# A change to a kernel

A Trainium2 kernel in raw Bass. Each change is traced through the code before it is run; then its result is given, and at the end why.

## The inputs

From the reference program:

~~~python
kernel_name = 'mk_gnn_resnorm_d4_gnn_r32_1283e8'
~~~

The reference program's inputs, by name, type and shape:

~~~text
x: float32 [50000, 128]
src: int32 [25000]
dst: int32 [25000]
edge_attr_16: float32 [25000, 16]
edge_type_8: int32 [25000]
edge_weight: float32 [25000]
edge_weight1: float32 [25000, 1]
L0_gnn_Wl0: float32 [128, 128]
L0_gnn_bl0: float32 [128]
L0_gnn_Wr0: float32 [128, 128]
L0_gnn_Wl1: float32 [128, 128]
L0_gnn_bl1: float32 [128]
L0_gnn_Wr1: float32 [128, 128]
L0_gnn_Wl2: float32 [128, 128]
L0_gnn_bl2: float32 [128]
L0_gnn_Wr2: float32 [128, 128]
L1_gnn_bond_W: float32 [16, 128]
L1_gnn_bond_b: float32 [128]
L1_gnn_eps: float32 [1]
L1_gnn_W1: float32 [128, 256]
L1_gnn_b1: float32 [256]
L1_gnn_W2: float32 [256, 128]
L1_gnn_b2: float32 [128]
L2_gnn_t: float32 [128]
L2_gnn_W1: float32 [128, 128]
L2_gnn_b1: float32 [128]
L2_gnn_g1: float32 [128]
L2_gnn_be1: float32 [128]
L2_gnn_W2: float32 [128, 128]
L2_gnn_b2: float32 [128]
L2_gnn_g2: float32 [128]
L2_gnn_be2: float32 [128]
L2_gnn_Wt: float32 [128, 128]
L2_gnn_bt: float32 [128]
L3_gnn_W1: float32 [8, 128, 128]
L3_gnn_loop_w1: float32 [128, 128]
L3_gnn_b1: float32 [128]
L3_gnn_W2: float32 [8, 128, 128]
L3_gnn_loop_w2: float32 [128, 128]
L3_gnn_b2: float32 [128]
~~~

## The kernel

This version passes the check below. Parts that the changes do not touch are left out, as marked.

~~~python
from contextlib import ExitStack
import concourse.bass as bass
from concourse import mybir
F32 = mybir.dt.float32
F16 = mybir.dt.float16
I32 = mybir.dt.int32
U16 = mybir.dt.uint16
ALU = mybir.AluOpType
ACT = mybir.ActivationFunctionType
AX = mybir.AxisListType
P = 128
N, E, D = 50000, 25000, 128
TILES = -(-E // P)
LAST = E - (TILES - 1) * P
BATCH = 7
BATCHES = TILES // BATCH
RING = 4
HALF = 512
PAIR = 2 * HALF
ROWS = HALF // P
LW = 2
WORD = 1 << 16
NPAIR = -(-N // PAIR)
NHALF = 2 * NPAIR
BLOCKS = PAIR // P
TOP = N - PAIR
EVERY = 3
GROUP = 2
MORE = 2
AHEAD = RING - 1
REL = 8
LATER = 2
DE = 16
HT = TILES // 2
# ... lines 35 to 40 stand in the diff
    def __init__(self, kind, layer, source, out, res=None, relu=False, norm=False):
        self.kind, self.layer, self.source, self.out = kind, layer, source, out
        self.res, self.relu, self.norm = res, relu, norm
class Counted:
    def __init__(self, semaphore, base):
        self.semaphore, self.base = semaphore, base
class StepSemaphores:
    PAIRS = ("loaded", "put", "feature_stored", "residual", "scaled_stored", "dinv_loaded")
# ... lines 49 to 55 stand in the diff
            totals[name] += total * used
            return at
        def pair(name, total, used=True):
            return [one(f"{name}{a}", total, used) for a in range(2)]
        rows, last, gin, gcn, two = part == 0, part >= 2, part == 3, part >= 4, part == 5
        self.loaded, self.stored = pair("loaded", 16 * NPAIR), pair("put", 16 * NPAIR)
        self.batch_in = one("taken", 0 if rel else BATCHES + gin)
        self.hi_done = one("high", (1 + rel) * BATCHES)
        self.lo_done = one("low", (1 + rel) * BATCHES)
        self.every_ready = one("every", NHALF)
        self.out_done = one("out", NHALF)
        self.feature_done = one("feature", NHALF)
        self.rows_done = one("rows", NHALF)
        self.rows_copied = one("rows_copied", NHALF)
        self.turned = one("turned", NHALF, rows or two)
        self.turn_copied = one("turn_copied", NHALF, rows or two)
        self.agg_done = one("agg", NHALF, rows and not rel)
        self.feature_stored = pair("feature_stored", 16 * NPAIR, not last or two)
        self.scaled_stored = pair("scaled_stored", 16 * NPAIR, gin)
        self.scaled = one("scaled", NPAIR, gin or part == 4)
        self.dinv_loaded = pair("dinv_loaded", 16 * NPAIR, gcn)
        self.gain_step, self.gained = one("gain_step", NPAIR, gcn), one("gained", NPAIR, gcn)
        self.bn2, self.var2, self.std2 = one("bn2", NPAIR, two), one("var2", NPAIR, two), one("std2", NPAIR, two)
        self.rstd2, self.moved2, self.normed2 = one("rstd2", NPAIR, two), one("moved2", NPAIR, two), one("normed2", NPAIR, two)
        self.sum_made = one("sum_made", NHALF, two)
        self.hidden_made = one("hidden_made", 2 * NHALF, gin)
        self.hidden_done = one("hidden_done", 2 * NHALF, gin)
        self.emb_done = one("emb_done", 2 * BATCHES + 2, gin)
        self.emb_used = one("emb_used", 2 * BATCHES + 4, gin)
        self.gelu_done = one("gelu_done", BATCHES + 1, gin)
# ... lines 86 to 93 stand in the diff
        self.copied = one("copied", BATCHES + 1, rel)
        self.et_done = one("turned_edges", 2 * (BATCHES + 2), rel)
        self.masked_done = one("masked_done", REL * (2 * BATCHES + 1), rel)
        self.masked_used = one("masked_used", REL * (2 * BATCHES + 1), rel)
class RoundSemaphores:
    def __init__(self, weights_in, weights_before, oh_ready, oh_used):
        self.weights_in, self.weights_before = weights_in, weights_before
        self.oh_ready, self.oh_used = oh_ready, oh_used
ROUNDS = [
    Round(SAGE, 0, "x", "s1", relu=True),
    Round(SAGE, 1, "s1", "s2", relu=True),
    Round(SAGE, 2, "s2", "x1", res="x", norm=True),
    Round(GIN, 0, "x1", "x2", res="x1", norm=True),
    Round(GCN, 1, "s1", "s2", relu=True, norm=True),
    Round(GCN, 2, "s2", "x3", res="x2", relu=True, norm=True),
    Round(RGCN, 1, "x3", "s1", relu=True),
    Round(RGCN, 2, "s1", "out", res="x3", norm=True),
]
NROUNDS = len(ROUNDS)
def part_of(rd):
    return {(SAGE, 0): 0, (SAGE, 1): 1, (SAGE, 2): 2, (RGCN, 1): 1, (RGCN, 2): 2, (GIN, 0): 3, (GCN, 1): 4, (GCN, 2): 5}[rd.kind, rd.layer]
def build_gnn(nc, A, out_ap, rounds=ROUNDS):
    ctx = ExitStack()
    with ctx:
        def sb(name, shape, dt=F32):
            return ctx.enter_context(nc.sbuf_tensor(name, shape, dt))
        def ps(name, shape):
            return ctx.enter_context(nc.psum_tensor(name, shape, F32))
        def sem(name):
            return ctx.enter_context(nc.semaphore(name))
        def flat(ap):
            return ap.rearrange("p a d -> p (a d)")
        dram = {"x": A["x"], "out": out_ap}
        feature = [nc.dram_tensor(f"feature{k}", (NHALF, P, HALF), F32, kind="Internal").ap() for k in range(2)]
        list2_dram = nc.dram_tensor("list2_scratch", (NHALF + 1, LW), U16, kind="Internal").ap()
        for name in ("s1", "s2", "x1", "x2", "x3"):
            dram[name] = nc.dram_tensor(f"node_{name}", (N, D), F32, kind="Internal").ap()
        type_dram = nc.dram_tensor("type_scratch", (BATCHES, BATCH * P), F16, kind="Internal").ap()
        dinv_dram = nc.dram_tensor("dinv_scratch", (NHALF, HALF), F32, kind="Internal").ap()
        raw = sb("raw", [P, RING * BATCH, D])
        msg = sb("msg", [P, TILES, 2 * D], F16)
        edge_v = sb("edge_v", [P, BATCH, D])
        attr_now = sb("attr_now", [P, P])
        src_i = sb("src_i", [P, TILES], I32)
        dst_f = sb("dst_f", [P, TILES])
        ew = sb("ew", [P, TILES])
        ew1 = sb("ew1", [P, TILES])
        type_in = sb("type_in", [P, RING, BATCH * P], F16)
        ecol = sb("ecol", [P, TILES, 4], F16)
        onehot = sb("onehot", [P, 2 * EVERY + MORE * GROUP, HALF], F16)
        h_in = sb("h_in", [P, BLOCKS, D])
        h_t = sb("h_t", [P, 2, HALF])
        agg_t = sb("agg_t", [P, 2, HALF])
        res_in = sb("res_in", [P, BLOCKS, D])
        u = sb("u", [P, BLOCKS, D])
        v_ring = sb("v_ring", [P, 2 * BLOCKS, D])
        v, o2 = v_ring[:, 0:BLOCKS, :], v_ring[:, BLOCKS:2 * BLOCKS, :]
        o = sb("o", [P, BLOCKS, D])
        hid = sb("hid", [P, 2, 2, HALF])
        more_masked = sb("more_masked", [P, REL - 4, HALF])
        masked = [hid[:, k // 2, k % 2, :] for k in range(4)] + [more_masked[:, k, :] for k in range(REL - 4)]
        total = hid[:, 0, :, :].rearrange("p q (k d) -> p (q k) d", d=D)
        stats = [sb(f"stats{n}", [P, BLOCKS, 6]) for n in range(2)]
# ... lines 157 to 162 stand in the diff
        inv_e = sb("inv_e", [P, TILES])
        sage_bias = sb("sage_bias", [P, 3])
        dinv = sb("dinv", [P, NHALF * 4])
        w = sb("w", [P, REL + 1, D])
        bond = sb("bond", [P, BATCH, D])
        bias = sb("bias", [P, D])
        gain = sb("gain", [P, D])
        shift = sb("shift", [P, D])
        b1_col = sb("b1_col", [P, 2])
        one_eps = sb("one_eps", [P, 1])
        t_col = sb("t_col", [P, 1])
        t_rep = sb("t_rep", [P, P])
        bt = sb("bt", [P, D])
        col_i = h_t[:, 0, :].bitcast(I32)
        lane_i = agg_t[:, 0, 0:2 * P].bitcast(I32)
        odd_i = agg_t[:, 1, 0:2 * NPAIR + 2].bitcast(I32)
        row_i = sb("row_i", [P, 1], I32)
        base_i = sb("base_i", [P, NHALF], I32)
        colf = sb("colf", [P, P])
        rowf = sb("rowf", [P, 1])
        iota = sb("iota", [P, HALF], F16)
        basef = sb("basef", [P, NHALF])
        negbase = sb("negbase", [P, NHALF])
        ident = sb("ident", [P, P])
        ones = sb("ones", [P, P])
        lists2 = sb("lists2", [1, (NHALF + 1) * LW], U16)
        words = lists2[:, :].bitcast(I32)
        dst_i = flat(res_in[:, 0:2, :])[:, 0:TILES].bitcast(I32)
        etype_f = flat(o[:, 2:4, :])[:, 0:TILES]
        etype_i = flat(res_in[:, 2:4, :])[:, 0:TILES].bitcast(I32)
        dst_rows = res_in[0:HT, 4:6, :].bitcast(I32)
        before, diag = (edge_v[:, k, :] for k in range(2))
        touch = edge_v[0:HT, 3:7, 0:NHALF]
        list2_f = sb("list2_f", [NHALF + 1, LW])
        list2_rows = sb("list2_rows", [NHALF + 1, LW], U16)
        whole = sb("whole", [NHALF, 1], I32)
        tile_no, odd_f = flat(v[:, 2:4, :])[:, 0:TILES], flat(v[:, 4:6, :])[:, 0:2 * NPAIR + 2]
        chosen, mirror = t_rep[0:NHALF, 0:NHALF + 1], bt[:, :]
        RUN = 2 * P
        tiles_dst = flat(v[0:HT, 0:2, :])
        same, run = hid[0:HT, 0, 0, 0:RUN], hid[0:HT, 0, 0, RUN:2 * RUN]
        tiles_back, same_back = hid[0:HT, 0, 1, 0:RUN], hid[0:HT, 0, 1, RUN:2 * RUN]
        run_back, run_ones = hid[0:HT, 1, 0, 0:RUN], hid[0:HT, 1, 0, RUN:2 * RUN]
        ends = hid[0:HT, 1, 1, 0:4 * HT]
        earlier_m, later_m = (more_masked[0:HT, k, 0:2 * TILES].rearrange("p (q t) -> p q t", q=2) for k in range(2))
        run_wide = more_masked[0:HT, 2, :].rearrange("p (k e) -> p k e", e=P)
        equal = more_masked[0:HT, 3, 0:TILES]
        back_sb = more_masked[:, 3, TILES:2 * TILES]
        at_first, at_last = flat(o2[:, 0:2, :])[:, 0:TILES], flat(o2[:, 2:4, :])[:, 0:TILES]
# ... lines 212 to 297 left out
        def is_last(it):
            return isinstance(it, int) and it == NPAIR - 1
        def exists(it):
            return not isinstance(it, int) or 0 <= it < NPAIR
# ... lines 302 to 320 left out
        def wait_apart(eng, semaphore, value):
            if isinstance(semaphore, Counted):
                semaphore, value = semaphore.semaphore, value + semaphore.base
            eng.wait_ge(semaphore, value)
            eng.sem_inc(passed, 1)
# ... lines 326 to 328 left out
        def half_of(it, a):
            return (0 if isinstance(it, int) and it == NPAIR - 1 else it * (-PAIR) + TOP) + a * HALF
# ... lines 331 to 340 left out
        def wait(eng, counted, value):
            if not isinstance(value, int) or value > 0:
                eng.wait_ge(counted.semaphore, value + counted.base)
        def run_steps(eng, step, end=NPAIR - 1, begin=2, extra=1):
# ... lines 345 to 348 left out
            for it in range(end, NPAIR + extra):
                step(it)
        def all_stored(eng, r):
            for counted_ in S[r].stored + (S[r].scaled_stored if rounds[r].kind == GIN else []) + (
                    S[r].feature_stored if part_of(rounds[r]) == 5 else []):
                wait(eng, counted_, 16 * NPAIR)
        def pair_list(eng, kind, row):
            first, second, third = packed(words[0:1, bass.ds(row, 3)], kind)
            i1 = group_of(eng, second)
            return ((tile_in(eng, first), group_of(eng, first), i1),
                    (tile_in(eng, second), i1, group_of(eng, third), tile_in(eng, third))), (first, second, third)
        def later_list(eng, kind, row):
            items, (first, second, third) = pair_list(eng, kind, row)
            return (batch_in_word(eng, second), batch_in_word(eng, first), batch_in_word(eng, third)), items
        def odd_list(eng, kind, row):
            items, (first, second, third) = pair_list(eng, kind, row)
            return (batch_in_word(eng, second), batch_in_word(eng, first)), items
        def single_list(eng, kind, row):
            first, second = packed(words[0:1, bass.ds(row, 2)], kind)
            return tile_in(eng, first), group_of(eng, first), group_of(eng, second)
# ... lines 369 to 380 left out
        def _(sp):
# ... lines 382 to 397 left out
            def sage(r, rd, k):
# ... lines 399 to 416 left out
                def residual(it, a):
                    if not exists(it):
                        return
                    wait(sp, q.sum_made if k == 5 else q.rows_copied, it * 2 + (a - 1))
                    sp.dma_start(half_buf(res_in, a), half_rows(res_rows, it, a)).then_inc(q.res_loaded[a].semaphore, 16)
                def store_scaled(it):
                    if not exists(it):
                        return
                    for a in range(2):
                        if isinstance(it, int) and it == NPAIR - 1:
# ... lines 427 to 434 left out
                def next_weights():
# ... lines 436 to 438 left out
                    if k == 4:
                        wait(sp, q.gained, NPAIR)
# ... lines 441 to 447 left out
                def store_table(it, a):
                    if not exists(it):
                        return
                    if isinstance(it, int) and it == NPAIR - 1 and a == 0:
                        next_weights()
                    if isinstance(it, int) and it == NPAIR - 1:
# ... lines 454 to 457 left out
                def store_rows(it):
                    if not exists(it):
                        return
                    if isinstance(it, int) and it == NPAIR - 1:
                        next_weights()
                    for a in range(2):
                        if isinstance(it, int) and it == NPAIR - 1:
                            wait(sp, q.stored[a], 16 * it)
                    wait(sp, q.scaled if k == 4 else q.normed2 if k == 5 else q.normed, it + 1)
# ... lines 467 to 517 left out
                run_steps(sp, step, NPAIR - 2, begin=4 if k >= 4 else 2, extra=4 if k == 5 else 3 if k == 4 else 1)
                if k == 3:
                    store_scaled(NPAIR - 1)
                if k < 2:
                    for a in range(2):
                        wait(sp, q.feature_stored[a], 16 * NPAIR)
# ... lines 524 to 535 left out
        def _(pool):
            nc.gpsimd.iota(col_i[:, :], pattern=[[1, ROWS], [ROWS, P]], base=0, channel_multiplier=0).then_inc(iotas, 1)
            nc.gpsimd.iota(lane_i[:, :], pattern=[[1, 2 * P]], base=0, channel_multiplier=0).then_inc(iotas, 1)
            nc.gpsimd.iota(odd_i[:, :], pattern=[[2, NPAIR + 1], [4, 2]], base=-1, channel_multiplier=0).then_inc(iotas, 1)
            nc.gpsimd.iota(row_i[:, :], pattern=[[0, 1]], base=0, channel_multiplier=1).then_inc(iotas, 1)
            nc.gpsimd.iota(base_i[:, :], pattern=[[-PAIR, NPAIR], [HALF, 2]], base=TOP,
# ... lines 542 to 628 left out
        def _(act):
# ... lines 630 to 632 left out
            def sage(r, k, rel):
# ... lines 634 to 703 left out
                def deviation(it):
                    if exists(it):
                        wait(act, q.var_done, it + 1)
                        nc.scalar.activation(std[0][:, :], mv[0][:, :, 1:2].rearrange("p b o -> p (b o)"), ACT.Sqrt,
                                             bias=eps_col[:, 0:1]).then_inc(q.std_done.semaphore, 1)
                def normalise(it, halves=(0, 1)):
                    if not exists(it):
                        return
                    if halves[0] == 0:
                        wait(act, q.moved, it + 1)
# ... lines 714 to 718 left out
                    for b in range(ROWS * halves[0], ROWS * (halves[-1] + 1)):
                        last = nc.scalar.activation(o[:, b, :], tile_ap(v_ring, (it % 2) * BLOCKS + b), ACT.Identity,
                                                    bias=nmr[0][:, b:b + 1], scale=rstd[0][:, b:b + 1])
                    if halves[-1] == 1:
                        last.then_inc(q.normed.semaphore, 1)
                def relu_out(it, a):
                    if exists(it):
                        wait_apart(act, q.rows_done, it * 2 + (a + 1))
                        nc.scalar.activation(flat(v_ring[:, bass.ds((it % 2) * BLOCKS + 4 * a, 4), :]), p_dense[:, a, :], ACT.Relu
                                             ).then_inc(q.rows_copied.semaphore, 1)
                def normalise_rows(it):
                    if not exists(it):
                        return
                    wait(act, q.moved, it + 1)
                    wait(act, q.gained, it)
                    act.sem_inc(passed, 1)
                    for b in range(BLOCKS):
                        last = nc.scalar.activation(u[:, b, :], tile_ap(v_ring, (it % 2) * BLOCKS + b), ACT.Identity,
                                                    bias=nmr[0][:, b:b + 1], scale=rstd[0][:, b:b + 1])
                    last.then_inc(q.normed.semaphore, 1)
                def scale_rows(it):
                    if not exists(it):
                        return
                    wait(act, q.gained, it + 1)
# ... lines 743 to 745 left out
                    for b in range(BLOCKS):
                        last = nc.scalar.activation(o[:, b, :], res_in[:, b, :], ACT.Copy,
                                                    scale=dinv[:, bass.ds(it * BLOCKS + b, 1)])
                    last.then_inc(q.scaled.semaphore, 1)
                def second_deviation(it):
                    if exists(it):
                        wait(act, q.var2, it + 1)
                        nc.scalar.activation(std[1][:, :], mv[1][:, :, 1:2].rearrange("p b o -> p (b o)"), ACT.Sqrt,
                                             bias=eps_col[:, 0:1]).then_inc(q.std2.semaphore, 1)
                def rows_turned(it, a):
                    if exists(it):
                        wait(act, q.turned, it * 2 + (a + 1))
                        wait(act, q.feature_stored[a], it * 16)
                        nc.scalar.activation(turned_rows[a], p_tr[:, :], ACT.Copy).then_inc(q.turn_copied.semaphore, 1)
                def second_normalise(it):
                    if not exists(it):
                        return
                    wait(act, q.moved2, it + 1)
                    wait(act, q.turned, it * 2)
                    for a in range(2):
                        wait(act, q.stored[a], it * 16)
                    for b in range(BLOCKS):
                        last = nc.scalar.activation(o[:, b, :], total[:, b, :], ACT.Identity,
                                                    bias=nmr[1][:, b:b + 1], scale=rstd[1][:, b:b + 1])
                    last.then_inc(q.normed2.semaphore, 1)
                def step(it):
                    batches(it)
                    if k == 4:
                        relu_out(it - 1, 1)
                        scale_rows(it - 3)
                        deviation(it - 1)
                        relu_out(it, 0)
                        normalise_rows(it - 1)
                        return
                    if k == 5:
                        relu_out(it - 1, 1)
                        second_normalise(it - 3)
                        rows_turned(it - 4, 1)
                        deviation(it - 1)
                        relu_out(it, 0)
                        rows_turned(it - 3, 0)
                        normalise_rows(it - 1)
                        second_deviation(it - 2)
                        return
                    if k == 0:
                        turn_copy(it, 1)
                        feature_out(it, 0)
                        table_out(it - 1, 1)
                        turn_copy(it + 1, 0)
                        feature_out(it, 1)
                        table_out(it, 0)
                    elif k == 1:
                        feature_out(it, 1)
                        table_out(it, 0)
                        feature_out(it + 1, 0)
                        table_out(it, 1)
# ... lines 802 to 808 stand in the diff
                        normalise(it - 1, (1,))
                    else:
                        feature_out(it, 1)
                        deviation(it - 1)
                        feature_out(it + 1, 0)
                        normalise(it - 1)
                if k == 3:
                    gelu(0)
                early_batches(act, PT, batch)
                if k == 0:
                    turn_copy(0, 0)
                elif k == 3:
                    sums_out(0, 0)
                elif k < 3:
                    feature_out(0, 0)
                run_steps(act, step, begin=4 if k >= 4 else 2, extra=4 if k == 5 else 3 if k == 4 else 1)
            for r, rd in enumerate(rounds):
                s = R[r]
                if rd.kind == SAGE:
                    sage(r, rd.layer, False)
                    if rd.layer == 2:
                        act.wait_ge(deg_ready, 1)
                        nc.scalar.activation(dinv[:, :], dinv[:, :], ACT.Sqrt).then_inc(deg_root, 1)
                    continue
                act.wait_ge(s.weights_in, weights_of[r] + s.weights_before)
                sage(r, part_of(rd), rd.kind == RGCN)
        @block.tensor
        def _(pe):
            PT = mybir.EngineType.PE
            pe.wait_ge(prep_to_pe, 1)
            for q in range(4):
                last = nc.tensor.transpose(p_tr[0:NHALF, q * NHALF:(q + 1) * NHALF],
                                           touch[0:HT, q, :], ident[0:HT, 0:HT])
            last.then_inc(pe_prep, 1)
            pe.wait_ge(prep_to_pe, 2)
            nc.tensor.matmul(p_edge[0:NHALF + 1, 0:1], before[0:NHALF, 0:NHALF + 1], n_items[0:NHALF, 0:1],
                             start=True, stop=True)
            nc.tensor.matmul(p_wide[0:NHALF, 0, 0:NHALF], ones[0:NHALF, 0:NHALF], diag[0:NHALF, 0:NHALF],
                             start=True, stop=True).then_inc(pe_prep, 1)
            pe.wait_ge(prep_to_pe, 3)
            nc.tensor.matmul(p_dense[0:NHALF + 1, 0, 0:1], chosen, n_batches[0:NHALF, 0:1],
                             start=True, stop=True).then_inc(pe_prep, 1)
            pe.wait_ge(prep_to_pe, 4)
            for q in range(2):
                nc.tensor.transpose(p_tr[0:HT, q * P:(q + 1) * P], etype_f[:, q * HT:(q + 1) * HT], ident[:, :])
            for q in range(2):
                nc.tensor.matmul(p_dense[0:HT, 1, q * P:(q + 1) * P], dst_f[:, q * HT:(q + 1) * HT], mirror,
                                 start=q == 0, stop=True, skip_group_check=True)
            nc.tensor.matmul(p_wide[:, 0, 0:4 * HT], ones[0:HT, :], ends, start=True, stop=True).then_inc(pe_prep, 1)
# ... lines 858 to 872 left out
            def sage(r, k, rel):
# ... lines 874 to 1005 left out
                def residual_sum(it, a):
                    if not exists(it):
                        return
                    wait(pe, q.gained, it)
                    nc.tensor.matmul(p_wide[:, a, :], ones_half, shift_parts, start=True, stop=True, skip_group_check=True)
                    wait(pe, q.res_loaded[a], it * 16 + 16)
                    nc.tensor.matmul(p_wide[:, a, :], ident[:, :], half_buf(res_in, a), start=False, stop=True,
                                     skip_group_check=True).then_inc(q.sum_made.semaphore, 1)
                def turn_rows(it, a):
                    if not exists(it):
                        return
                    wait(pe, q.normed2, it + 1)
# ... lines 1018 to 1113 left out
        def _(dve):
# ... lines 1115 to 1127 left out
            V.memset(eps_col[:, :], EPS)
# ... lines 1129 to 1136 left out
            for a in range(2):
                link(V.memset(basef[:, NHALF - 2 + a:NHALF - 1 + a], float(a * HALF)))
# ... lines 1139 to 1141 left out
            V.tensor_scalar(mirror, colf[:, :], rowf[:, 0:1], float(P - 1), ALU.add, ALU.is_equal)
# ... lines 1143 to 1148 left out
            V.tensor_scalar(col[0][:, :], rowf[:, :], float(LAST), None, ALU.is_lt)
            link(V.tensor_scalar(last_tile, last_tile, 1.0, None, ALU.add))
            link(V.tensor_tensor(last_tile, last_tile, col[0][:, :], ALU.mult))
            link(V.tensor_scalar(last_tile, last_tile, -1.0, None, ALU.add))
# ... lines 1153 to 1162 left out
            link(V.tensor_tensor(low, low, rows, ALU.add))
# ... lines 1164 to 1166 left out
            for q in range(2):
                V.tensor_scalar(col[q][0:HT, :], rowf[0:HT, :], -1.0, float(2 * P - q * HT), ALU.mult, ALU.add)
                V.tensor_scalar(col[2 + q][0:HT, :], rowf[0:HT, :], float(1 + q * HT), None, ALU.add)
                V.tensor_scalar(high, basef[0:HT, :], t_max[:, q:q + 1], None, ALU.is_le)
                link(V.tensor_scalar(both, basef[0:HT, :], float(HALF - 1), t_min[:, q:q + 1], ALU.add, ALU.is_ge))
# ... lines 1172 to 1181 left out
            link(V.tensor_scalar(first, near, -1.0, float(2 * P), ALU.mult, ALU.add))
            link(V.tensor_tensor(first, first, some, ALU.mult))
            link(V.tensor_scalar(first, first, float(TILES - EVERY), None, ALU.min))
            link(V.tensor_scalar(last1, first, float(EVERY), None, ALU.add))
            link(V.tensor_tensor(last1, last1, far, ALU.max))
            link(V.scalar_tensor_tensor(out=some, in0=last1, scalar=float(-EVERY), in1=first,
                                        op0=ALU.add, op1=ALU.subtract))
            link(V.tensor_scalar(o[g, 1, 0:GROUPS], colf[g, 0:GROUPS], float(GROUP), some, ALU.mult, ALU.is_lt))
            link(V.tensor_reduce(n_items[g, :], o[g, 1, 0:GROUPS], AX.X, ALU.add))
            link(V.tensor_scalar(some, n_items[g, :], float(-GROUP), float(TILES - EVERY), ALU.mult, ALU.add))
            link(V.tensor_tensor(first, first, some, ALU.min))
            link(V.tensor_scalar(last1, n_items[g, :], float(GROUP), float(EVERY), ALU.mult, ALU.add))
            link(V.tensor_tensor(last1, last1, first, ALU.add))
# ... lines 1195 to 1199 left out
            link(V.scalar_tensor_tensor(out=seen, in0=seen, scalar=-0.5 * AHEAD * BATCH, in1=p_wide[g, 0, g],
                                        op0=ALU.mult, op1=ALU.add))
            link(V.tensor_reduce(needed, seen, AX.X, ALU.max))
            link(V.tensor_scalar(o[g, 1, 0:BATCHES], colf[g, 0:BATCHES], float(BATCH), needed, ALU.mult, ALU.is_lt))
            link(V.tensor_reduce(n_batches[g, :], o[g, 1, 0:BATCHES], AX.X, ALU.add))
            link(V.tensor_scalar(some, rowf[g, :], 1.0 / 3.0, 0.5 - LATER, ALU.mult, ALU.add))
            link(V.tensor_scalar(some, some, float(BATCHES), None, ALU.min))
            link(V.tensor_tensor(n_batches[g, :], n_batches[g, :], some, ALU.max))
            link(V.tensor_scalar(far, rowf[g, :], float(NHALF - 1), float(BATCHES), ALU.is_equal, ALU.mult))
# ... lines 1209 to 1215 left out
            link(V.tensor_tensor(list2_f[g, 1:2], list2_f[g, 1:2], first, ALU.add))
# ... lines 1217 to 1220 left out
            for q in range(2):
                V.tensor_scalar(tile_col[q], rowf[0:HT, :], float(q * HT), None, ALU.add)
# ... lines 1223 to 1225 left out
            def runs(out, flags, source):
                V.memset(flags, 0.0)
                link(V.tensor_copy(out, run_ones))
                for q in range(2):
                    last = V.tensor_tensor(flags[:, q * P + 1:(q + 1) * P], source[:, q * P + 1:(q + 1) * P],
                                           source[:, q * P:(q + 1) * P - 1], ALU.is_equal)
                link(last)
                link(V.tensor_tensor_scan(out, flags, run_ones, 0.0, ALU.mult, ALU.add))
# ... lines 1234 to 1255 left out
            link(V.tensor_tensor(at_first, at_first, at_last, ALU.add))
            dve.wait_ge(pe_prep, 6)
            link(V.tensor_tensor(at_first, at_first, in_tile, ALU.add))
            link(V.tensor_scalar(at_first, at_first, -1.0, 1.0, ALU.add, ALU.max))
            V.reciprocal(inv_e[:, :], at_first).then_inc(inv_ready, 1)
            dve.wait_ge(types_stored, 16)
            dve.wait_ge(lists_in, 16)
            def sage_round(r, k, rel):
                q, rounds_s = S[r], R[r]
                def embedded_sum(e):
                    wait_apart(dve, q.batch_in, e + 1)
                    for part, (j0, j1) in enumerate(QUARTERS):
                        wait_apart(dve, q.emb_done, 2 * e + (part + 1))
                        V.tensor_tensor(
                            edge_v[:, j0:j1, :], raw[:, bass.ds((e % RING) * BATCH + j0, j1 - j0), :],
                            embedded[part][:, 0:(j1 - j0) * D].rearrange("p (j d) -> p j d", d=D), ALU.add
                            ).then_inc(q.emb_used.semaphore, 1)
                def masks(e, part):
# ... lines 1274 to 1276 left out
                    for m in range(REL):
                        wait(dve, q.masked_used, e * (2 * REL) + (part * REL + m + 1))
                        V.scalar_tensor_tensor(
                            out=masked[m][:, cols],
                            in0=flat(type_in[:, bass.ds(e % RING, 1), j0 * P:j1 * P]), scalar=float(m),
# ... lines 1282 to 1349 left out
                def onehots(it, these):
                    if not rel:
                        first_onehots(it, 0, these[0])
                    more_onehots(it, 0, these)
                def batches_ahead(these):
                    if these:
                        each_batch(dve, *these, batch)
                def sums(it, a):
                    if k or rel or not exists(it):
                        return
                    wait(dve, q.turned, it * 2 + (a + 1))
                    wait(dve, q.out_done, it * 2 + (a - 1))
                    V.tensor_copy(agg_t[:, a, :], p_agg[:, a, :]).then_inc(q.agg_done.semaphore, 1)
                def degrees(it, a):
                    if k != 2 or rel or not exists(it):
                        return
                    wait_apart(dve, q.out_done, it * 2 + (a + 1))
                    V.tensor_reduce(deg[:, bass.ds(it * BLOCKS + 4 * a, 4)],
                                    p_dense[:, a, 0:16].rearrange("p (b c) -> p b c", c=4)[:, :, 0:3], AX.X, ALU.add)
                def add(it, a):
                    if k < 2 or not exists(it):
                        return
                    wait(dve, q.rows_done, it * 2 + (a + 1))
                    wait(dve, q.res_loaded[a], it * 16 + 16)
                    if a == 0:
                        wait(dve, q.normed, it - 1)
                    V.tensor_tensor(v_ring[:, bass.ds((it % 2) * BLOCKS + 4 * a, 4), :],
                                    (p_dense if rel or k == 3 else p_wide)[:, a, :].rearrange("p (b d) -> p b d", d=D),
                                    res_in[:, 4 * a:4 * a + 4, :], ALU.add).then_inc(q.rows_copied.semaphore, 1)
                def statistics(it, a):
                    if k < 2 or not exists(it):
                        return
                    wait_apart(dve, q.rows_copied, it * 2 + (a + 1))
                    for b in range(4 * a, 4 * a + 4):
                        last = V.bn_stats(stats[0][:, b, :], tile_ap(v_ring, (it % 2) * BLOCKS + b))
                    last.then_inc(q.bn_done.semaphore, 1)
                    if a == 1:
                        wait_apart(dve, q.bn_done, it * 2 + 2)
                        for b in range(BLOCKS):
                            last = V.bn_aggr(mv[0][:, b, :], stats[0][:, b, :])
                        last.then_inc(q.var_done.semaphore, 1)
                def scale_and_move(it):
                    if k < 2 or not exists(it):
                        return
                    wait(dve, q.std_done, it + 1)
                    wait(dve, q.normed, it)
                    V.reciprocal(rstd[0][:, :], std[0][:, :]).then_inc(q.rstd_done.semaphore, 1)
                    wait(dve, q.rstd_done, it + 1)
# ... lines 1398 to 1403 stand in the diff
                    wait(dve, q.out_done, it * 2 + (a + 1))
                    wait(dve, q.dinv_loaded[a], it * 16 + 16)
                    wait(dve, q.rows_done, it * 2 + (a - 1))
                    V.tensor_tensor(agg_t[:, a, :], p_agg[:, a, :], dinv_row[:, a, :], ALU.mult
                                    ).then_inc(q.feature_done.semaphore, 1)
                def wide(row):
                    return row[:, :].unsqueeze(1).to_broadcast([P, BLOCKS, D])
                def gain_pass(it):
                    if not exists(it):
                        return
                    wait(dve, q.normed, it + 1)
                    V.tensor_tensor(u[:, :, :], u[:, :, :], wide(gain), ALU.mult).then_inc(q.gain_step.semaphore, 1)
                def shift(it):
                    if exists(it):
                        wait(dve, q.gain_step, it + 1)
                        wait(dve, q.scaled, it)
                        V.tensor_tensor(res_in[:, :, :], u[:, :, :], wide(bt), ALU.add).then_inc(q.gained.semaphore, 1)
                        return
                def total_and_statistics(it):
                    if not exists(it):
                        return
                    wait(dve, q.gain_step, it + 1)
                    wait(dve, q.sum_made, it * 2 + 2)
                    wait(dve, q.normed2, it)
                    V.tensor_tensor(total[:, :, :], u[:, :, :], p_wide[:, :, :].rearrange("p a (b d) -> p (a b) d", d=D),
                                    ALU.add).then_inc(q.gained.semaphore, 1)
                    wait_apart(dve, q.gained, it + 1)
                    for b in range(BLOCKS):
                        last = V.bn_stats(stats[1][:, b, :], total[:, b, :])
                    last.then_inc(q.bn2.semaphore, 1)
                    wait_apart(dve, q.bn2, it + 1)
                    for b in range(BLOCKS):
                        last = V.bn_aggr(mv[1][:, b, :], stats[1][:, b, :])
                    last.then_inc(q.var2.semaphore, 1)
                def second_scale_and_move(it):
                    if not exists(it):
                        return
                    wait(dve, q.std2, it + 1)
                    wait(dve, q.normed2, it)
                    V.reciprocal(rstd[1][:, :], std[1][:, :]).then_inc(q.rstd2.semaphore, 1)
                    wait(dve, q.rstd2, it + 1)
                    V.scalar_tensor_tensor(out=nmr[1][:, :], in0=mv[1][:, :, 0:1].rearrange("p b o -> p (b o)"),
                                           scalar=-1.0, in1=rstd[1][:, :], op0=ALU.mult, op1=ALU.mult
                                           ).then_inc(q.moved2.semaphore, 1)
                def first_gcn_step(it):
                    now, after, ahead = next_items(it)
                    if now:
                        onehots(it + 1, now)
                    scaled_sums(it, 1)
                    statistics(it - 1, 0)
                    statistics(it - 1, 1)
                    gain_pass(it - 2)
                    if now:
                        first_onehots(it + 1, 1, after)
                    scale_and_move(it - 1)
                    shift(it - 2)
                    scaled_sums(it + 1, 0)
                    batches_ahead(ahead)
                def second_gcn_step(it):
                    now, after, ahead = next_items(it)
                    if now:
                        onehots(it + 1, now)
                    scaled_sums(it, 1)
                    statistics(it - 1, 0)
                    statistics(it - 1, 1)
                    scale_and_move(it - 1)
                    if now:
                        first_onehots(it + 1, 1, after)
                    total_and_statistics(it - 2)
                    scaled_sums(it + 1, 0)
                    second_scale_and_move(it - 2)
                    gain_pass(it - 1)
                    batches_ahead(ahead)
                def scale_rows(it):
                    if not exists(it):
                        return
                    wait(dve, q.normed, it + 1)
                    for a in range(2):
                        wait(dve, q.scaled_stored[a], it * 16)
                    V.tensor_tensor(u[:, :, :], o[:, :, :],
                                    dinv[:, bass.ds(it * BLOCKS, BLOCKS)].unsqueeze(2).to_broadcast([P, BLOCKS, D]),
                                    ALU.mult).then_inc(q.scaled.semaphore, 1)
                def gin_step(it):
                    now, after, ahead = next_items(it)
                    if now:
# ... lines 1489 to 1498 stand in the diff
                    now, after, ahead = next_items(it)
                    degrees(it, 0)
                    if now:
                        onehots(it + 1, now)
                    statistics(it - 1, 0)
                    add(it - 1, 1)
                    statistics(it - 1, 1)
                    degrees(it, 1)
                    if now:
                        first_onehots(it + 1, 1, after)
                    scale_and_move(it - 1)
                    add(it, 0)
                    batches_ahead(ahead)
                def step(it):
                    if k == 2 and not rel:
                        mean_step(it)
                        return
                    if k == 3:
                        gin_step(it)
                        return
                    if k == 4:
                        first_gcn_step(it)
                        return
                    if k == 5:
                        second_gcn_step(it)
                        return
                    now, after, ahead = next_items(it)
                    sums(it, 0)
                    degrees(it, 0)
                    if now:
                        onehots(it + 1, now)
                    scale_and_move(it - 1)
                    add(it, 0)
                    statistics(it, 0)
                    sums(it, 1)
                    degrees(it, 1)
                    if now:
                        first_onehots(it + 1, 1, after)
                    add(it, 1)
                    statistics(it, 1)
                    batches_ahead(ahead)
                if r:
                    wait(dve, S[r - 1].out_done, NHALF)
                now, after = pair_list(dve, PT, 0)[0]
                first_onehots(0, 0, now[0])
                first_onehots(0, 1, after[0])
                if k == 3:
                    embedded_sum(0)
# ... lines 1547 to 1553 left out
                if k == 3:
                    scale_rows(NPAIR - 1)
            def exact_parts(row, parts):
# ... lines 1557 to 1562 left out
                for m in (1, 2):
                    link(V.scalar_tensor_tensor(out=part_rest, in0=part_half[m], scalar=ident[0:3, m:m + 1],
                                                in1=part_rest, op0=ALU.mult, op1=ALU.add))
                for b in range(ROWS):
                    link(V.tensor_copy(parts[:, b * D:(b + 1) * D], part_rest))
            def round_constants(k):
                V.memset(ones_half, 1.0)
                exact_parts(bias, bias_parts)
                if k == 3:
                    link(V.tensor_scalar(one_eps[:, :], one_eps[:, :], 1.0, None, ALU.add))
# ... lines 1573 to 1580 left out
                else:
                    V.tensor_scalar(t_rep[:, :], ones[:, :], t_col[:, 0:1], None, ALU.mult).then_inc(const_pe, 1)
                    dve.wait_ge(const_used, 1)
                    link(V.tensor_tensor(bt[:, :], bt[:, :], p_wide[:, 0, 0:D], ALU.add))
                    link(V.tensor_scalar(bt[:, :], bt[:, :], 0.0, None, ALU.max))
                    link(V.tensor_tensor(bt[:, :], bt[:, :], shift[:, :], ALU.add))
                V.drain().then_inc(constants, 1)
            for r, rd in enumerate(rounds):
                s = R[r]
                if rd.kind == SAGE:
# ... lines 1591 to 1593 left out
                    link(V.tensor_scalar(deg[:, :], deg[:, :], 2.0, None, ALU.add))
                    V.tensor_scalar(dinv[:, :], deg[:, :], 1e-30, None, ALU.max).then_inc(deg_ready, 1)
                    dve.wait_ge(deg_root, 1)
                    link(V.reciprocal(dinv[:, :], dinv[:, :]))
# ... lines 1598 to 1639 left out
~~~

## The check

Each version is built for the chip and then run in the instruction-level simulator with its race detector on. The run must end, and the outputs must be finite and agree with the reference within bounds. A version can fail by a data race, a semaphore race, a deadlock, NaN or inf, wrong values, a read of memory that it has not written, or a refusal by the build. The simulator fills memory that was never written with NaN and refuses most reads of bytes that still belong to an earlier tile.

## Change 1, to the kernel above

~~~diff
--- before.py
+++ after.py
@@ -35,6 +35,8 @@
 GROUPS = -(-TILES // GROUP)
 TURNS = BATCHES // RING
 EPS = 1e-5
+HALF_BITS = float(0x1fbd1df5)
+ROOT_STEPS = 8
 assert TILES % BATCH == 0 and BATCHES % RING == 0 and TILES % 2 == 0
 SAGE, GIN, GCN, RGCN = "sage", "gin", "gcn", "rgcn"
 class Round:
@@ -49,7 +51,7 @@
     NAMES = ("taken", "high", "low", "every", "out", "feature", "rows", "rows_copied", "turned", "turn_copied", "agg",
              "bn", "var", "std", "rstd", "moved", "normed", "copied", "turned_edges", "masked_done", "masked_used",
              "hidden_made", "hidden_done", "scaled", "emb_done", "emb_used", "gelu_done", "weighed_edges",
-             "gain_step", "gained", "bn2", "var2", "std2", "rstd2", "moved2", "normed2", "sum_made")
+             "gain_step", "gained", "root", "bn2", "var2", "std2", "rstd2", "moved2", "normed2", "sum_made")
     def __init__(self, shared, totals, part, rel):
         def one(name, total, used=True):
             at = Counted(shared[name], totals[name])
@@ -86,8 +88,9 @@
         self.weighed = one("weighed_edges", BATCHES + 1, gin)
         self.res_loaded = pair("residual", 16 * NPAIR, last and part != 4)
         self.bn_done = one("bn", NHALF, last)
+        self.root = one("root", ROOT_STEPS * NPAIR, gin)
         self.var_done = one("var", NPAIR, last)
-        self.std_done = one("std", NPAIR, last)
+        self.std_done = one("std", NPAIR, last and not gin)
         self.rstd_done = one("rstd", NPAIR, last)
         self.moved = one("moved", NPAIR, last)
         self.normed = one("normed", NPAIR, last)
@@ -157,6 +160,7 @@
         mv = [sb(f"mv{n}", [P, BLOCKS, 2]) for n in range(2)]
         std = [sb(f"std{n}", [P, BLOCKS]) for n in range(2)]
         eps_col = sb("eps_col", [P, 1])
+        root_r = sb("root_r", [P, BLOCKS])
         rstd = [sb(f"rstd{n}", [P, BLOCKS]) for n in range(2)]
         nmr = [sb(f"nmr{n}", [P, BLOCKS]) for n in range(2)]
         deg = sb("deg", [P, NHALF * 4])
@@ -802,7 +806,6 @@
                     elif k == 3:
                         sums_out(it, 1)
                         hidden(it, 0)
-                        deviation(it - 1)
                         sums_out(it + 1, 0)
                         normalise(it - 1, (0,))
                         hidden(it, 1)
@@ -1398,6 +1401,42 @@
                     V.scalar_tensor_tensor(out=nmr[0][:, :], in0=mv[0][:, :, 0:1].rearrange("p b o -> p (b o)"),
                                            scalar=-1.0, in1=rstd[0][:, :], op0=ALU.mult, op1=ALU.mult
                                            ).then_inc(q.moved.semaphore, 1)
+                x16, guess, second = std[0], std[1], rstd[1]
+                quotient, inverse = nmr[1], root_r
+                def root_variance(it):
+                    if exists(it):
+                        wait_apart(dve, q.var_done, it + 1)
+                        V.tensor_scalar(x16[:, :], mv[0][:, :, 1:2].rearrange("p b o -> p (b o)"), EPS, 1.0 / 16.0,
+                                        ALU.add, ALU.mult).then_inc(q.root.semaphore, 1)
+                def root_guess(it):
+                    if exists(it):
+                        wait_apart(dve, q.root, it * ROOT_STEPS + 1)
+                        V.tensor_scalar(guess[:, :].bitcast(I32), x16[:, :].bitcast(I32), 0.5, HALF_BITS,
+                                        ALU.mult, ALU.add).then_inc(q.root.semaphore, 1)
+                def root_inverse(it, m):
+                    if exists(it):
+                        wait_apart(dve, q.root, it * ROOT_STEPS + m)
+                        V.reciprocal(inverse[:, :], (guess if m == 2 else second)[:, :]).then_inc(q.root.semaphore, 1)
+                def root_quotient(it, m):
+                    if exists(it):
+                        wait_apart(dve, q.root, it * ROOT_STEPS + m)
+                        V.scalar_tensor_tensor(out=quotient[:, :], in0=x16[:, :], scalar=1.0 if m == 3 else 4.0,
+                                               in1=inverse[:, :], op0=ALU.mult, op1=ALU.mult
+                                               ).then_inc(q.root.semaphore, 1)
+                def root_sum(it, m):
+                    if exists(it):
+                        wait_apart(dve, q.root, it * ROOT_STEPS + m)
+                        V.tensor_tensor((second if m == 4 else guess)[:, :], quotient[:, :],
+                                        (guess if m == 4 else second)[:, :], ALU.add).then_inc(q.root.semaphore, 1)
+                def inverse_and_move(it):
+                    if exists(it):
+                        wait(dve, q.normed, it)
+                        wait_apart(dve, q.root, it * ROOT_STEPS + 8)
+                        V.reciprocal(rstd[0][:, :], guess[:, :]).then_inc(q.rstd_done.semaphore, 1)
+                        wait(dve, q.rstd_done, it + 1)
+                        V.scalar_tensor_tensor(out=nmr[0][:, :], in0=mv[0][:, :, 0:1].rearrange("p b o -> p (b o)"),
+                                               scalar=-1.0, in1=rstd[0][:, :], op0=ALU.mult, op1=ALU.mult
+                                               ).then_inc(q.moved.semaphore, 1)
                 def scaled_sums(it, a):
                     if not exists(it):
                         return
@@ -1489,10 +1528,18 @@
                         onehots(it + 1, now)
                     add(it - 1, 1)
                     statistics(it - 1, 1)
+                    root_variance(it - 1)
+                    root_guess(it - 1)
                     scale_rows(it - 2)
+                    root_inverse(it - 1, 2)
+                    root_quotient(it - 1, 3)
+                    root_sum(it - 1, 4)
+                    root_inverse(it - 1, 5)
+                    root_quotient(it - 1, 6)
+                    root_sum(it - 1, 7)
                     if now:
                         first_onehots(it + 1, 1, after)
-                    scale_and_move(it - 1)
+                    inverse_and_move(it - 1)
                     add(it, 0)
                     statistics(it, 0)
                 def mean_step(it):
~~~

### Trace

**1. The hunks, in order.**
- Constants: `HALF_BITS = float(0x1fbd1df5)` and `ROOT_STEPS = 8`.
- `NAMES`: a new shared semaphore name, `"root"`.
- Counts: `self.root = one("root", ROOT_STEPS * NPAIR, gin)`; `std_done` becomes used only for `last and not gin`.
- SBUF: `root_r`, [P, 8] fp32, 32 bytes per partition.
- ScalarE: `deviation(it - 1)` leaves the `k == 3` step.
- VectorE: helpers over `std[0]`, `std[1]`, `rstd[1]`, `nmr[1]` and `root_r`, plus `inverse_and_move`.
- `gin_step`: the helpers go in around `scale_rows(it - 2)`, and `inverse_and_move` takes the place of `scale_and_move`.

**2. Semaphore counts.** Does each wait on `root` match the increments? For trip `it`, the variance step gives 8it+1. The guess waits 8it+1 and gives +2. `root_inverse(…, 2)` waits +2 and gives +3; `root_quotient(…, 3)` gives +4; `root_sum(…, 4)` gives +5; then 5, 6 and 7 give +6, +7 and +8. `inverse_and_move` waits `it * ROOT_STEPS + 8`. For it=0 this is 1 to 8; for it=24 it is 193 to 200; for it=48 it is 385 to 392. NPAIR = 49, and 8·49 = 392, the declared total. All increments come from VectorE, each behind a wait on the one before, so no wait can be met by a different increment. The first one of a trip, `root_variance`, follows the previous trip's wait for +8.

**3. `std_done`.** With `deviation` gone from round 3, is any wait left without an increment? `deviation` was the incrementer and `scale_and_move` the printed waiter; both leave the GIN step together. `totals[name] += total * used` adds nothing for this round, so the GCN rounds start at the base round 2 left, which is the real value. That accounting agrees.

**4. Arithmetic.** Does the chain give sqrt(var + eps)? `x16` is (v+EPS)/16. The guess reads its bits as int32, multiplies by 0.5, adds 0x1fbd1df5 and writes int32. For v near 1: bits 0x3d800000 = 1031798784, half is 515899392, plus 532487669 is 1048387061 = 0x3e7d1df5, about 0.247, against the true 0.25. The Trainium skill's VectorE page says integers are converted to fp32 and are exact only below 2^24. At about 2^30 the rounding is some 64 units of the last bit, under 1e-5 relative, harmless for a seed a few percent off.

Then `second = guess + x16/guess` is 2s', where s' is one Newton step. Next `quotient = 4·x16/second` = 2·x16/s', and `guess = quotient + second` = 2(s' + x16/s') = 4s''. Since s'' approximates sqrt(v+EPS)/4, the result is sqrt(v+EPS). An error of 3.5% becomes 6e-4 and then about 2e-7. At the floor, v = 0, x16 = 6.25e-7 is positive and normal, so no division by zero and no NaN appears. The scale factors are right.

**5. Read after write on VectorE.** The skill warns that a same-engine read after write without a semaphore reads stale data. Each producer is checked with its first consumer:
- mv to x16: `wait_apart(dve, q.var_done, it + 1)`.
- x16 to guess: root +1; guess to inverse: +2; inverse to quotient: +3; quotient to second: +4.
- second to inverse: +5; inverse to quotient: +6; quotient and second to guess: +7; guess to `rstd[0]`: +8; `rstd[0]` to `nmr[0]`: `rstd_done`.

Every value has a wait between write and read.

**6. Overwrites.** Can a scratch tile be rewritten while still read?
- x16: its last reader is the m=6 quotient, finished by the wait at +7, before the next trip's variance.
- guess: rewritten at m=7 after the m=4 sum has completed; next trip, `root_guess` follows the wait on `rstd_done` that covers its last reader.
- inverse: rewritten at m=5 after the quotient counted +4. quotient: rewritten at m=6 after the sum counted +5.
- `rstd[0]` and `nmr[0]`: ScalarE's `normalise` reads them; `wait(dve, q.normed, it)` still comes before both writes.
- `mv[0]`: the next `bn_aggr` comes behind `wait_apart(dve, q.bn_done, it * 2 + 2)`, met by a `bn_stats` issued after the `nmr` operation of the trip before, and the ScalarE reader has gone.

No overlap is left here.

**7. Other rounds' use of the borrowed tiles.** `std[0]` was last written by ScalarE in round 2, and VectorE waited on `std_done` and then `rstd_done` for its read. In round 4 ScalarE writes it only after `var_done` of that round, which VectorE reaches after the whole root chain. `std[1]`, `rstd[1]` and `nmr[1]` serve `second_deviation` and `second_scale_and_move`, which run only at k == 5. `second_deviation` waits `var2`, incremented by VectorE much later. First touch in GIN is a full [P, 8] write, so no unwritten bytes are read.

**8. Deadlock.** VectorE now waits for `normed` of `it - 2` in `scale_rows` with a half-done root behind it. That `normalise(it - 2)` belongs to ScalarE's step it−1 and needs `moved` count it−1, given in VectorE's previous step. `inverse_and_move(it - 1)` waits `normed` ≥ it−1, the same event. ScalarE's `normalise(it - 1)` waits `moved` ≥ it, which comes at the old position in the VectorE step, after the one-hots. One round trip to ScalarE has been removed and no edge added, so no cycle forms. At the tail, it = 49 processes index 48, and `scale_rows(NPAIR - 1)` follows the loop.

**9. Ordering lost on ScalarE.** Did the removed `var_done` wait protect `sums_out(it + 1, 0)`? That wait implied that VectorE's add of trip it−1 was done. The body of `sums_out` is left out, so its own waits are not visible. Directly after it, `normalise(it - 1, (0,))` waits `moved`, which comes later than `var_done`, so only that one call can run earlier. Nothing printed shows a buffer it shares with VectorE's add or statistics.

**10. Legality.** The operands are [P, 8] SBUF fp32 or int32 tiles starting at partition 0, so the VectorE quadrant hazard for two inputs does not arise. 4-byte alignment holds under the bitcast. The immediates are fp32. `reciprocal`, `tensor_scalar` and `scalar_tensor_tensor` already appear in these argument orders. `"root"` is in `NAMES` before `one` looks it up. The 32 added bytes are small and the total cannot be formed from the printed lines. The names `second` and `inverse` become locals of `sage_round`; no printed line uses them beforehand.

**11. Weighing.** No fault was met. The riskiest new access is `guess`, read and rewritten as int32 and fp32 in scratch shared with round 7's second normalisation; it is closed by `wait_apart(dve, q.root, it * ROOT_STEPS + 8)` and the following `rstd_done` wait. What remains uncertain is the unseen `sums_out` and the int32 arithmetic in the simulator. The forecast is a pass.

Verdict before the run: it passes the check (chance of passing: 86 in 100).

### Result

The version passed the check. It also gave the right result on a Trainium2 chip.

## Why change 1 passed

A near version deadlocked:

~~~text
DeadlockException: Deadlock detected!
simulate(): machine quiescent with 23 timeline(s) still parked — deadlock:
  Core 0: DVE waits for ACT, ACT waits for DVE.
  The program has branches, so an instruction said to be still to come may never run.
  Core 0: DVE is stuck at I-28972 (Reciprocal, kernel.py:1399): std (Sem140) is 50 and must be >= 99. ACT I-8620 (Activation, kernel.py:711) would add 1, but comes 27 instructions after I-8560, where ACT is stuck; 14 more instructions would add to it.
[cut]
~~~

From that version to this one:

~~~diff
--- before.py
+++ after.py
@@ -91,5 +91,5 @@
         self.root = one("root", ROOT_STEPS * NPAIR, gin)
         self.var_done = one("var", NPAIR, last)
-        self.std_done = one("std", NPAIR, last)
+        self.std_done = one("std", NPAIR, last and not gin)
         self.rstd_done = one("rstd", NPAIR, last)
         self.moved = one("moved", NPAIR, last)
~~~

The rule comes from the code: `one` gives each round a base on a shared semaphore, and `totals[name] += total * used` moves the next round's base whether or not anything increments it. So a total must equal the increments really issued.

The change removes `deviation(it - 1)` from ScalarE's `k == 3` step, the only printed incrementer of `std_done` in GIN, and replaces `scale_and_move(it - 1)`, its waiter, with `inverse_and_move(it - 1)`. The total then has to become `last and not gin`.

The near version kept `last`. Round 2 gives 49 increments (NPAIR = 49); GIN reserves 49 more that nobody issues, so the first GCN round starts at base 98. Its first wait, `wait(dve, q.std_done, it + 1)` at `it` = 0, needs 99. The message agrees: std "is 50 and must be >= 99", that is 49 plus one `deviation` of the GCN round. VectorE stops before its reciprocal; ScalarE waits for VectorE, likely on `moved`.

The other new risk, stale same-engine reads, which the Trainium skill's VectorE page reports without a semaphore, is closed by a wait before each dependent operation: on `q.var_done` for the first, on `q.root` inside the chain, on `q.rstd_done` for the last. The counts on `root` run from 1 to 392 = 8·49.

The trace in hindsight. The forecast was right. Step 3 decided it: the incrementer and the waiter leave together, and the unused total leaves the GCN base where round 2 ended.

Step 11 is false in "round 7's second normalisation": `second_deviation` and `second_scale_and_move` run only at k == 5, which is index 5 of `ROUNDS`; index 7 is RGCN. The conclusion is unaffected. Step 10's "no printed line uses them beforehand" is too wide: `pair_list` and `single_list` use the name `second`, but as their own local, so nothing is shadowed.

Step 9 rested on the left-out body of `sums_out`, and step 8's tail on the left-out call that runs VectorE's loop. The simulator pass settles that neither fails there, and that the int32 seed is good enough. The correct chip run supports the seed on the chip too.

To carry over. When a change removes the increments of a semaphore shared between rounds through cumulative bases, check that the round's declared total drops with them, and compute the first wait of the next round that uses it.
